# A change to a kernel

A Trainium2 kernel in Tile. Each change is traced through the code before it is run; then its result is given, and at the end why.

## The kernel

This version passes the check below.

~~~python
from contextlib import ExitStack
import concourse.bass as bass
import concourse.tile as tile
from concourse import mybir
from concourse._compat import with_exitstack
F32 = mybir.dt.float32
F32R = mybir.dt.float32r
I32 = mybir.dt.int32
U32 = mybir.dt.uint32
AF = mybir.ActivationFunctionType
ALU = mybir.AluOpType
AX = mybir.AxisListType
PS = bass.MemoryType.PSUM
DR = bass.MemoryType.DRAM
N, D, L, H, DH = 512, 256, 1601, 16, 16
E, HID = 8, 1024
NLT = 13
CH = [(0, 384), (384, 384), (768, 384), (1152, 449)]
LAG = 2
AHEAD = 3
BLK = 256
EPS = 1e-5
@with_exitstack
def gated_xattn_moe(ctx: ExitStack, tc, x, ctxT, g1, g2, wqT, wkT, wvT, woT, rwT, w1, w2, cmat, crow, out):
    nc = tc.nc
    B = x.shape[0]
    T = B * N
    CAP = T
    NROW = E * CAP + BLK
    NBLK = (2 * T + E * (BLK - 1)) // BLK
    def pe(ins):
        tc.keep_in_program_order(ins)
    xnt = nc.dram_tensor("xn_table", (T + 128, D), F32).ap()
    lst = nc.dram_tensor("slot_list", (NROW, 2), I32).ap()
    const = ctx.enter_context(tc.tile_pool(name="const", bufs=1))
    ident = const.tile([128, 128], F32, name="ident")
    nc.sync.dma_start(out=ident, in_=cmat[0])
    upper = const.tile([128, 128], F32, name="upper")
    nc.sync.dma_start(out=upper, in_=cmat[1])
    ones = const.tile([128, 128], F32, name="ones")
    nc.gpsimd.memset(ones, 1.0)
    rows = const.tile([128, 3, 64], F32, name="rows")
    nc.sync.dma_start(out=rows, in_=crow)
    iota8 = rows[:, 0, 0:E]
    ebase = rows[:, 1, 0:E]
    iotab = rows[:, 2, 0:NBLK]
    pidf = rows[:, 0, 63:64]
    mhalf = const.tile([128, 4], F32, name="mhalf")
    nc.gpsimd.memset(mhalf, -0.5)
    tg = const.tile([128, 2], F32, name="tg")
    nc.sync.dma_start(out=tg[:, 0:1], in_=g1.rearrange("(a b) -> a b", a=1).to_broadcast([128, 1]))
    nc.sync.dma_start(out=tg[:, 1:2], in_=g2.rearrange("(a b) -> a b", a=1).to_broadcast([128, 1]))
    nc.scalar.activation(tg, tg, AF.Tanh)
    cum = const.tile([128, E], F32, name="cum")
    nc.gpsimd.memset(cum, 0.0)
    actx = ExitStack()
    w = actx.enter_context(tc.tile_pool(name="w", bufs=1))
    ws = {}
    for nm, src in (("q", wqT), ("k", wkT), ("v", wvT), ("o", woT)):
        t = w.tile([128, 2, D], F32, name="w" + nm)
        nc.sync.dma_start(out=t, in_=src.rearrange("(k p) f -> p k f", p=128))
        ws[nm] = t
    rw = w.tile([128, 2, E], F32, name="rw")
    nc.sync.dma_start(out=rw, in_=rwT.rearrange("(k p) e -> p k e", p=128))
    li = w.tile([128, NROW // 128, 2], I32, name="li")
    nc.gpsimd.memset(li.rearrange("p a c -> p (a c)"), 0)
    nc.vector.tensor_scalar(li[:, :, 0], li[:, :, 0], pidf, float(T), ALU.add, ALU.add)
    nc.sync.dma_start(out=lst.rearrange("(a p) c -> p a c", p=128), in_=li)
    z = w.tile([128, D], F32, name="z")
    nc.gpsimd.memset(z, 0.0)
    nc.sync.dma_start(out=xnt[T:T + 128, :], in_=z)
    nc.sync.dma_start(out=out[T:T + 128, :], in_=z)
    NQ = 4
    qzs = []
    for i in range(NQ):
        t = w.tile([128, 4, N], F32R, name=f"qz{i}")
        nc.vector.memset(t.rearrange("p a n -> p (a n)").bitcast(F32), 0.0)
        qzs.append(t)
    vxs = []
    for i in range(2):
        t = w.tile([128, NLT, H, DH + 1], F32, name=f"vx{i}")
        nc.gpsimd.memset(t[:, :, :, DH], 1.0)
        vxs.append(t)
    NV = LAG + 2
    vps = []
    for i in range(NV):
        t = w.tile([128, 4, 32], F32, name=f"vp{i}")
        nc.gpsimd.memset(t.rearrange("p a n -> p (a n)"), 0.0)
        vps.append(t)
    dpool = actx.enter_context(tc.tile_pool(name="dscr", bufs=2, space=DR))
    cpool = actx.enter_context(tc.tile_pool(name="ctx", bufs=3))
    kstp = actx.enter_context(tc.tile_pool(name="kst", bufs=3))
    ktp = actx.enter_context(tc.tile_pool(name="kt", bufs=4))
    xp = actx.enter_context(tc.tile_pool(name="xp", bufs=1))
    sm = actx.enter_context(tc.tile_pool(name="sm", bufs=4))
    ep = actx.enter_context(tc.tile_pool(name="ep", bufs=LAG + 1))
    sps = actx.enter_context(tc.tile_pool(name="sps", bufs=3, space=PS))
    avp = actx.enter_context(tc.tile_pool(name="avp", bufs=1, space=PS))
    mps = actx.enter_context(tc.tile_pool(name="mps", bufs=1, space=PS))
    KT, QZ, XT = {}, {}, {}
    def misc(name):
        t = mps.tile([128, 512], F32, name=name, tag="misc")
        return t
    def layernorm(src, dst, nm):
        st = sm.tile([128, 4, 6], F32, name="st" + nm, tag="st", bufs=2)
        mv = sm.tile([128, 4, 2], F32, name="mv" + nm, tag="mv", bufs=2)
        for t in range(4):
            nc.vector.bn_stats(st[:, t, :], src[:, t, :])
            nc.vector.bn_aggr(mv[:, t, :], st[:, t, :])
        rs = sm.tile([128, 4], F32, name="rs" + nm, tag="rs", bufs=2)
        nm_ = sm.tile([128, 4], F32, name="nm" + nm, tag="nmn", bufs=2)
        nc.gpsimd.tensor_scalar(rs, mv[:, :, 1], EPS, None, ALU.add)
        nc.gpsimd.tensor_tensor(rs, rs, mhalf, ALU.pow)
        nc.gpsimd.tensor_scalar(nm_, mv[:, :, 0], -1.0, None, ALU.mult)
        for t in range(4):
            nc.gpsimd.tensor_scalar(dst[:, t, :], src[:, t, :], nm_[:, t:t + 1], rs[:, t:t + 1], ALU.add, ALU.mult)
    def transposed(src, dst, k, nm):
        ps = misc(nm)
        for t in range(4):
            pe(nc.tensor.transpose(ps[:, 128 * t:128 * t + 128], src[:, t, 128 * k:128 * k + 128], ident))
        nc.vector.tensor_copy(dst[:, k, :], ps)
    def prep(b):
        xt = xp.tile([128, 4, D], F32, name=f"x{b}", tag="x", bufs=2)
        nc.sync.dma_start(out=xt, in_=x[b].rearrange("(t p) d -> p t d", p=128))
        XT[b] = xt
        cts = []
        for c, (o, n) in enumerate(CH):
            ct = cpool.tile([128, 2, 449], F32, name=f"ct{b}_{c}", tag="ct")
            nc.sync.dma_start(out=ct[:, :, 0:n], in_=ctxT[b].rearrange("(k p) l -> p k l", p=128)[:, :, o:o + n])
            cts.append(ct)
            if c == 2:
                break
        xn = xp.tile([128, 4, D], F32, name=f"xn{b}", tag="xn")
        layernorm(xt, xn, f"a{b}")
        yield
        xnT = xp.tile([128, 2, N], F32, name=f"xnT{b}", tag="xnT")
        for k in range(2):
            transposed(xn, xnT, k, f"tp{b}_{k}")
            yield
        qd = dpool.tile([2, D, N], F32, name=f"qd{b}", tag="qd")
        for m in range(2):
            ps = misc(f"qp{b}_{m}")
            for k in range(2):
                pe(nc.tensor.matmul(ps, ws["q"][:, k, 128 * m:128 * m + 128], xnT[:, k, :], start=k == 0, stop=k == 1))
            qs = kstp.tile([128, 2, N], F32R, name=f"qs{b}_{m}", tag="kst")
            nc.scalar.activation(qs[:, 0, :], ps, AF.Copy, scale=-1.0 / 16.0)
            nc.vector.scalar_tensor_tensor(qs[:, 1, :], ps, -1.0 / 16.0, qs[:, 0, :].bitcast(F32), ALU.mult, ALU.subtract)
            nc.sync.dma_start(out=qd[:, 128 * m:128 * m + 128, :].rearrange("a p n -> p a n"), in_=qs.bitcast(F32))
            yield
        kd = dpool.tile([2, D, L], F32, name=f"kd{b}", tag="kd")
        vx = vxs[b % 2]
        for c, (o, n) in enumerate(CH):
            if c == 3:
                ct = cpool.tile([128, 2, 449], F32, name=f"ct{b}_{c}", tag="ct")
                nc.sync.dma_start(out=ct[:, :, 0:n], in_=ctxT[b].rearrange("(k p) l -> p k l", p=128)[:, :, o:o + n])
                cts.append(ct)
            ct = cts[c]
            for m in range(2):
                ps = misc(f"kp{b}_{c}_{m}")
                for k in range(2):
                    pe(nc.tensor.matmul(ps[:, 0:n], ws["k"][:, k, 128 * m:128 * m + 128], ct[:, k, 0:n], start=k == 0, stop=k == 1))
                ks = kstp.tile([128, 2, N], F32R, name=f"ks{b}_{c}_{m}", tag="kst")
                nc.scalar.copy(ks[:, 0, 0:n], ps[:, 0:n])
                nc.vector.tensor_tensor(ks[:, 1, 0:n], ps[:, 0:n], ks[:, 0, 0:n].bitcast(F32), ALU.subtract)
                nc.sync.dma_start(out=kd[:, 128 * m:128 * m + 128, o:o + n].rearrange("a p l -> p a l"), in_=ks[:, :, 0:n].bitcast(F32))
                yield
            lts = list(range(o // 128, o // 128 + 3)) + ([12] if c == 3 else [])
            for g in range(0, len(lts), 2):
                sub = lts[g:g + 2]
                ps = misc(f"vq{b}_{c}_{g}")
                for i, lt in enumerate(sub):
                    r = min(128, L - 128 * lt)
                    lo = 128 * lt - o
                    for k in range(2):
                        pe(nc.tensor.matmul(ps[0:r, 256 * i:256 * i + 256], ct[:, k, lo:lo + r], ws["v"][:, k, :], start=k == 0, stop=k == 1))
                rr = [min(128, L - 128 * lt) for lt in sub]
                if len(set(rr)) == 1:
                    nc.vector.tensor_copy(vx[0:rr[0], sub[0]:sub[0] + len(sub), :, 0:DH],
                                          ps[0:rr[0], 0:256 * len(sub)].rearrange("p (s h d) -> p s h d", s=len(sub), d=DH))
                else:
                    for i, lt in enumerate(sub):
                        nc.vector.tensor_copy(vx[0:rr[i], lt, :, 0:DH], ps[0:rr[i], 256 * i:256 * i + 256].rearrange("p (h d) -> p h d", d=DH))
                yield
        SRC[b] = (kd, qd)
    SRC = {}
    loaded = set()
    s_done = set()
    def load_heads():
        for b in SRC:
            for hg in range(4):
                if (b, hg) in loaded or (b > 0 and (b - 1, hg) not in s_done):
                    continue
                loaded.add((b, hg))
                kd, qd = SRC[b]
                kt = ktp.tile([128, 2, L], F32R, name=f"kt{b}_{hg}", tag="kt")
                qz = qzs[hg]
                for par in range(2):
                    for r in range(4):
                        p0 = 64 * par + 16 * r
                        s = kd[r // 2, 64 * hg:64 * hg + 64, :].rearrange("(p a d) l -> a d p l", p=2, a=2)[par]
                        nc.sync.dma_start(out=kt[p0:p0 + 16, :, :].bitcast(F32), in_=s)
                        s = qd[r % 2, 64 * hg:64 * hg + 64, :].rearrange("(p a d) n -> a d p n", p=2, a=2)[par]
                        nc.sync.dma_start(out=qz[p0:p0 + 16].rearrange("q (p a) n -> q a p n", a=2)[:, par].bitcast(F32), in_=s)
                KT[b, hg] = kt
                QZ[b, hg] = qz
                if b > 0:
                    return
    AN = {}
    def post_hg(b, hg, avs):
        if hg == 0:
            an = xp.tile([128, 4, D], F32, name=f"an{b}", tag="an")
            AN[b] = an
        ps = misc(f"avt{b}_{hg}")
        for t in range(4):
            pe(nc.tensor.transpose(ps[:, 128 * t:128 * t + 128], avs[:, 128 * t:128 * t + 128], ident))
        v = ps.rearrange("p (t j c) -> p t j c", t=4, j=4)
        rd = sm.tile([128, 4, 4], F32, name=f"rd{b}_{hg}", tag="rd", bufs=2)
        nc.vector.reciprocal(rd, v[:, :, :, DH])
        nc.vector.tensor_tensor(AN[b][:, :, 64 * hg:64 * hg + 64].rearrange("p t (j d) -> p t j d", d=DH), v[:, :, :, 0:DH],
                                rd.unsqueeze(3).to_broadcast([128, 4, 4, DH]), ALU.mult)
        yield
        if hg == 3:
            yield from post(b)
    def post(b):
        an, xt = AN[b], XT[b]
        anT = xp.tile([128, 2, N], F32, name=f"anT{b}", tag="xnT2")
        for k in range(2):
            transposed(an, anT, k, f"at{b}_{k}")
            yield
        x1 = xp.tile([128, 4, D], F32, name=f"x1{b}", tag="x1")
        for g in range(2):
            ps = misc(f"op{b}_{g}")
            for i in range(2):
                t = 2 * g + i
                for k in range(2):
                    pe(nc.tensor.matmul(ps[:, 256 * i:256 * i + 256], anT[:, k, 128 * t:128 * t + 128], ws["o"][:, k, :], start=k == 0, stop=k == 1))
            nc.vector.scalar_tensor_tensor(x1[:, 2 * g:2 * g + 2, :].rearrange("p a d -> p (a d)"), ps, tg[:, 0:1],
                                           xt[:, 2 * g:2 * g + 2, :].rearrange("p a d -> p (a d)"), ALU.mult, ALU.add)
            yield
        nc.sync.dma_start(out=out[N * b:N * b + N, :].rearrange("(t p) d -> p t d", p=128), in_=x1)
        xn = xp.tile([128, 4, D], F32, name=f"xm{b}", tag="an")
        layernorm(x1, xn, f"f{b}")
        nc.sync.dma_start(out=xnt[N * b:N * b + N, :].rearrange("(t p) d -> p t d", p=128), in_=xn)
        yield
        xnT = xp.tile([128, 2, N], F32, name=f"xmT{b}", tag="xnT2")
        for k in range(2):
            transposed(xn, xnT, k, f"xt{b}_{k}")
            yield
        ps = misc(f"lg{b}")
        for t in range(4):
            for k in range(2):
                pe(nc.tensor.matmul(ps[:, E * t:E * t + E], xnT[:, k, 128 * t:128 * t + 128], rw[:, k, :], start=k == 0, stop=k == 1))
        lg = sm.tile([128, 4, E], F32, name=f"lgs{b}", tag="lg", bufs=2)
        nc.vector.tensor_copy(lg.rearrange("p t e -> p (t e)"), ps[:, 0:4 * E])
        yield
        mx = sm.tile([128, 4, 8], F32, name=f"mx{b}", tag="mx", bufs=2)
        ix = sm.tile([128, 4, 8], U32, name=f"ix{b}", tag="ix", bufs=2)
        for t in range(4):
            nc.vector.max(mx[:, t, :], lg[:, t, :])
            nc.vector.max_index(ix[:, t, :], mx[:, t, :], lg[:, t, :])
        ixf = sm.tile([128, 2, 4], F32, name=f"ixf{b}", tag="ixf", bufs=2)
        nc.vector.tensor_copy(ixf, ix[:, :, 0:2].rearrange("p t k -> p k t"))
        oh = sm.tile([128, 2, 4, E], F32, name=f"oh{b}", tag="oh", bufs=2)
        for k in range(2):
            nc.vector.tensor_tensor(oh[:, k], iota8.unsqueeze(1).to_broadcast([128, 4, E]),
                                    ixf[:, k, :].unsqueeze(2).to_broadcast([128, 4, E]), ALU.is_equal)
        ms = sm.tile([128, 4, E], F32, name=f"ms{b}", tag="ms", bufs=2)
        nc.gpsimd.tensor_tensor(ms, oh[:, 0], oh[:, 1], ALU.add)
        cs = sm.tile([128, 4, E], F32, name=f"cs{b}", tag="cs", bufs=2)
        for t in range(4):
            nc.gpsimd.tensor_copy(cs[:, t, :], cum)
            nc.gpsimd.tensor_tensor(cum, cum, ms[:, t, :], ALU.add)
        yield
        ps = misc(f"rk{b}")
        for t in range(4):
            pe(nc.tensor.matmul(ps[:, E * t:E * t + E], upper, ms[:, t, :], start=True, stop=False))
            pe(nc.tensor.matmul(ps[:, E * t:E * t + E], ones, cs[:, t, :], start=False, stop=True))
        rk = sm.tile([128, 4, E], F32, name=f"rks{b}", tag="rk", bufs=2)
        nc.vector.tensor_tensor(rk, ps[:, 0:4 * E].rearrange("p (t e) -> p t e", e=E), ebase.unsqueeze(1).to_broadcast([128, 4, E]), ALU.add)
        yield
        for k in range(2):
            nc.gpsimd.tensor_tensor(oh[:, k], oh[:, k], rk, ALU.mult)
        df = sm.tile([128, 2, 4], F32, name=f"df{b}", tag="df", bufs=2)
        nc.vector.tensor_reduce(df, oh, AX.X, ALU.add)
        di = sm.tile([128, 8], I32, name=f"di{b}", tag="di", bufs=2)
        nc.vector.tensor_copy(di, df.rearrange("p k t -> p (k t)"))
        ee = sm.tile([128, 4], F32, name=f"ee{b}", tag="ee", bufs=2)
        nc.gpsimd.tensor_tensor(ee, mx[:, :, 1], mx[:, :, 0], ALU.subtract)
        nc.scalar.activation(ee, ee, AF.Exp)
        wt = sm.tile([128, 2, 4], F32, name=f"wt{b}", tag="wt", bufs=2)
        nc.gpsimd.tensor_scalar(wt[:, 0, :], ee, 1.0, None, ALU.add)
        nc.vector.reciprocal(wt[:, 0, :], wt[:, 0, :])
        nc.gpsimd.tensor_tensor(wt[:, 1, :], ee, wt[:, 0, :], ALU.mult)
        en = sm.tile([128, 8, 2], I32, name=f"en{b}", tag="en", bufs=2)
        nc.gpsimd.tensor_scalar(en[:, :, 1].bitcast(F32), wt.rearrange("p k t -> p (k t)"), tg[:, 1:2], None, ALU.mult)
        for t in range(4):
            nc.gpsimd.tensor_scalar(en[:, t::4, 0], pidf.to_broadcast([128, 2]), float(N * b + 128 * t), None, ALU.add)
        for i in range(8):
            nc.gpsimd.indirect_dma_start(out=lst, out_offset=bass.IndirectOffsetOnAxis(di[:, i:i + 1], 0),
                                         in_=en[:, i, :], in_offset=None, bounds_check=NROW - 1, oob_is_err=False)
            if i % 2:
                yield
    def run_all(g):
        for _ in g:
            pass
    work = []
    def step(n=1):
        for _ in range(n):
            while work:
                try:
                    next(work[0])
                    break
                except StopIteration:
                    work.pop(0)
    run_all(prep(0))
    load_heads()
    its = [(b, hg, lt) for b in range(B) for hg in range(4) for lt in range(NLT)]
    NP = 2 * len(its)
    S, ET = {}, {}
    av = [None]
    def rows_of(lt):
        return min(128, L - 128 * lt)
    def emit_s(p):
        if p >= NP:
            return
        b, hg, lt = its[p // 2]
        pr = p % 2
        r = rows_of(lt)
        s = sps.tile([128, 2, N], F32, name=f"s{p}", tag="s")
        S[p] = s
        for h in range(2):
            pe(nc.tensor.matmul(s[0:r, h, :], KT[b, hg][:, pr, 128 * lt:128 * lt + r], QZ[b, hg][:, 2 * pr + h, :], start=True, stop=True))
        if lt == NLT - 1 and pr == 1:
            s_done.add((b, hg))
    def emit_av(it):
        if it < 0 or it >= len(its):
            return
        b, hg, lt = its[it]
        r = rows_of(lt)
        if lt == 0:
            a = avp.tile([128, N], F32, name=f"av{it}", tag="av")
            av[0] = a
        for j in range(4):
            pe(nc.tensor.matmul(av[0][32 * j:32 * j + 32, :], vps[it % NV][0:r, j, :], ET[it][0:r, j, :], start=lt == 0, stop=lt == NLT - 1))
        del ET[it]
        if lt == NLT - 1:
            avs = sm.tile([128, N], F32, name=f"avs{it}", tag="avs", bufs=2)
            nc.scalar.copy(avs, av[0])
            work.insert(0, post_hg(b, hg, avs))
    for p in range(AHEAD):
        emit_s(p)
    for p in range(NP + 2 * LAG):
        it, pr = p // 2, p % 2
        if p < NP:
            b, hg, lt = its[it]
            r = rows_of(lt)
            if hg == 0 and lt == 0 and pr == 0 and b + 1 < B:
                work.append(prep(b + 1))
            if pr == 0:
                e = ep.tile([128, 4, N], F32, name=f"e{it}", tag="e")
                ET[it] = e
                rc = sm.tile([128, 4], F32, name=f"rc{it}", tag="rc")
            s = S.pop(p)
            nm = sm.tile([128, 2], F32, name=f"nm{p}", tag="nm")
            nc.vector.tensor_reduce(nm[0:r], s[0:r], AX.X, ALU.min)
            for h in range(2):
                j = 2 * pr + h
                nc.scalar.activation(ET[it][0:r, j, :], s[0:r, h, :], AF.Exp, bias=nm[0:r, h:h + 1], scale=-1.0, accum_out=rc[0:r, j:j + 1])
            if pr == 1:
                nc.vector.reciprocal(rc[0:r], rc[0:r])
                nc.gpsimd.tensor_tensor(vps[it % NV][0:r, :, 0:DH + 1], vxs[b % 2][0:r, lt, 4 * hg:4 * hg + 4, :],
                                        rc[0:r].unsqueeze(2).to_broadcast([r, 4, DH + 1]), ALU.mult)
        emit_s(p + AHEAD)
        if pr == 0:
            emit_av(it - LAG)
        else:
            step()
            load_heads()
    while work:
        step()
    actx.close()
    fctx = ExitStack()
    fc = fctx.enter_context(tc.tile_pool(name="fc", bufs=1))
    wp = fctx.enter_context(tc.tile_pool(name="fw", bufs=2))
    fp = fctx.enter_context(tc.tile_pool(name="fp", bufs=2))
    tps = fctx.enter_context(tc.tile_pool(name="tps", bufs=2, space=PS))
    hps = fctx.enter_context(tc.tile_pool(name="hps", bufs=3, space=PS))
    yps = fctx.enter_context(tc.tile_pool(name="yps", bufs=2, space=PS))
    ps = tps.tile([128, 512], F32, name="cnt", tag="t")
    pe(nc.tensor.matmul(ps[:, 0:E], ones, cum, start=True, stop=True))
    ci = fc.tile([128, E], I32, name="ci")
    nc.vector.tensor_scalar(ci, ps[:, 0:E], float(BLK - 1), None, ALU.add)
    nc.vector.tensor_scalar(ci, ci, 8, None, ALU.arith_shift_right)
    nb = fc.tile([128, E], F32, name="nb")
    nc.vector.tensor_copy(nb, ci)
    cb = fc.tile([128, E], F32, name="cb")
    nc.vector.tensor_copy(cb[:, 0:1], nb[:, 0:1])
    for e in range(1, E):
        nc.vector.tensor_tensor(cb[:, e:e + 1], cb[:, e - 1:e], nb[:, e:e + 1], ALU.add)
    be = fc.tile([128, NBLK], F32, name="be")
    bs = fc.tile([128, NBLK], F32, name="bs")
    tmp = fc.tile([128, NBLK], F32, name="tmp")
    nc.vector.memset(be, 0.0)
    nc.vector.memset(bs, 0.0)
    for e in range(E):
        nc.vector.tensor_scalar(tmp, iotab, cb[:, e:e + 1], None, ALU.is_ge)
        nc.vector.tensor_tensor(be, be, tmp, ALU.add)
        nc.vector.scalar_tensor_tensor(bs, tmp, nb[:, e:e + 1], bs, ALU.mult, ALU.add)
    nc.vector.tensor_tensor(bs, iotab, bs, ALU.subtract)
    nc.vector.tensor_scalar(bs, bs, float(BLK), None, ALU.mult)
    nc.vector.scalar_tensor_tensor(bs, be, float(CAP), bs, ALU.mult, ALU.add)
    bi = fc.tile([128, 2, NBLK], I32, name="bi")
    nc.vector.tensor_scalar(bi[:, 0, :], bs, float(E * CAP), None, ALU.min)
    nc.vector.tensor_scalar(bi[:, 1, :], be, float(E - 1), None, ALU.min)
    st = {}
    sp_last = [None]
    def pin_sp(n0):
        for ins in list(nc.cur_bb.bb.instructions)[n0:]:
            if ins.engine == mybir.EngineType.SP:
                if sp_last[0] is not None:
                    tc.add_manual_dep(ins, sp_last[0], mybir.DependencyInfo(mybir.DependencyClass.NoSync, mybir.DependencyReason.DATA), reason="order")
                sp_last[0] = ins.name
    def load(i):
        n0 = len(nc.cur_bb.bb.instructions)
        row = nc.sync.value_load(bi[0:1, 0, i:i + 1], min_val=0, max_val=E * CAP)
        ex = nc.sync.value_load(bi[0:1, 1, i:i + 1], min_val=0, max_val=E - 1)
        ids = fp.tile([128, 2, 2], I32, name=f"ids{i}", tag="ids", bufs=4)
        nc.sync.dma_start(out=ids, in_=lst[bass.DynSlice(row, BLK), :].rearrange("(s p) c -> p s c", p=128))
        wa = wp.tile([128, 2, HID], F32, name=f"wa{i}", tag="wa")
        nc.sync.dma_start(out=wa, in_=w1[bass.DynSlice(ex, 1), :, :].rearrange("o (k p) h -> p (o k) h", p=128))
        wb = wp.tile([128, 8, D], F32, name=f"wb{i}", tag="wb")
        nc.sync.dma_start(out=wb, in_=w2[bass.DynSlice(ex, 1), :, :].rearrange("o (k p) h -> p (o k) h", p=128))
        pin_sp(n0)
        xr = fp.tile([128, 2, D], F32, name=f"xr{i}", tag="xr")
        for s in range(2):
            nc.gpsimd.indirect_dma_start(out=xr[:, s, :], out_offset=None, in_=xnt, in_offset=bass.IndirectOffsetOnAxis(ids[:, s, 0:1], 0),
                                         bounds_check=T + 127, oob_is_err=False)
        was = wp.tile([128, 2, 2, HID], F32R, name=f"was{i}", tag="was")
        wbs = wp.tile([128, 2, 8, D], F32R, name=f"wbs{i}", tag="wbs")
        for src, dst in ((wa.rearrange("p k h -> p (k h)"), was.rearrange("p a k h -> p a (k h)")),
                         (wb.rearrange("p k h -> p (k h)"), wbs.rearrange("p a k h -> p a (k h)"))):
            nc.scalar.copy(dst[:, 0, :], src)
            nc.gpsimd.tensor_tensor(dst[:, 1, :], src, dst[:, 0, :].bitcast(F32), ALU.subtract)
        st[i] = (ids, xr, was, wbs)
    def xpose(i):
        ids, xr, was, wbs = st[i]
        ps = tps.tile([128, 512], F32, name=f"xps{i}", tag="t")
        for k in range(2):
            for s in range(2):
                pe(nc.tensor.transpose(ps[:, 256 * k + 128 * s:256 * k + 128 * s + 128], xr[:, s, 128 * k:128 * k + 128], ident))
        xs = fp.tile([128, 2, 2, BLK], F32R, name=f"xs{i}", tag="xs")
        nc.vector.tensor_copy(xs[:, 0].rearrange("p k n -> p (k n)"), ps)
        nc.vector.tensor_tensor(xs[:, 1].rearrange("p k n -> p (k n)"), ps, xs[:, 0].rearrange("p k n -> p (k n)").bitcast(F32), ALU.subtract)
        st[i] = (ids, xs, was, wbs)
    def gemm1(i):
        ids, xs, was, wbs = st[i]
        hs = fp.tile([128, 2, 8, BLK], F32R, name=f"hs{i}", tag="hs")
        for g in range(4):
            ps = hps.tile([128, 2, BLK], F32, name=f"hp{i}_{g}", tag="h")
            for u in range(2):
                m = 2 * g + u
                n = 0
                for k in range(2):
                    for a, c in ((0, 0), (0, 1), (1, 0)):
                        pe(nc.tensor.matmul(ps[:, u, :], was[:, a, k, 128 * m:128 * m + 128], xs[:, c, k, :], start=n == 0, stop=n == 5))
                        n += 1
            gl = fp.tile([128, 2, BLK], F32, name=f"gl{i}_{g}", tag="gl", bufs=3)
            nc.scalar.activation(gl, ps, AF.Gelu)
            nc.vector.tensor_copy(hs[:, 0, 2 * g:2 * g + 2, :], gl)
            nc.vector.tensor_tensor(hs[:, 1, 2 * g:2 * g + 2, :], gl, hs[:, 0, 2 * g:2 * g + 2, :].bitcast(F32), ALU.subtract)
        st[i] = (ids, hs, wbs)
    def gemm2(i):
        ids, hs, wbs = st.pop(i)
        ps = yps.tile([128, 2, D], F32, name=f"yp{i}", tag="y")
        ys = fp.tile([128, 2, D], F32, name=f"ys{i}", tag="ys")
        for s in range(2):
            n = 0
            for k in range(8):
                for a, c in ((0, 0), (0, 1), (1, 0)):
                    pe(nc.tensor.matmul(ps[:, s, :], hs[:, a, k, 128 * s:128 * s + 128], wbs[:, c, k, :], start=n == 0, stop=n == 23))
                    n += 1
            nc.vector.tensor_scalar(ys[:, s, :], ps[:, s, :], ids[:, s, 1:2].bitcast(F32), None, ALU.mult)
            nc.gpsimd.indirect_dma_start(out=out, out_offset=bass.IndirectOffsetOnAxis(ids[:, s, 0:1], 0), in_=ys[:, s, :], in_offset=None,
                                         bounds_check=T + 127, oob_is_err=True, compute_op=ALU.add)
    load(0)
    xpose(0)
    load(1)
    gemm1(0)
    for i in range(NBLK):
        if i + 1 < NBLK:
            xpose(i + 1)
            gemm1(i + 1)
        gemm2(i)
        if i + 2 < NBLK:
            load(i + 2)
    fctx.close()
_INS = ["x", "ctx_1024", "g_xattn", "g_ffn", "L0_xattn_Wq", "L0_xattn_Wk", "L0_xattn_Wv", "L0_xattn_Wo", "L0_ffn_router_w", "L0_ffn_w1", "L0_ffn_w2"]
def _layout(inputs):
    import numpy as np
    c = np.ascontiguousarray
    B = inputs["x"].shape[0]
    a = {
        "x": c(inputs["x"]),
        "ctxT": c(np.transpose(inputs["ctx_1024"], (0, 2, 1))),
        "g1": c(inputs["g_xattn"]),
        "g2": c(inputs["g_ffn"]),
        "wqT": c(np.transpose(inputs["L0_xattn_Wq"])),
        "wkT": c(np.transpose(inputs["L0_xattn_Wk"])),
        "wvT": c(np.transpose(inputs["L0_xattn_Wv"])),
        "woT": c(np.transpose(inputs["L0_xattn_Wo"])),
        "rwT": c(np.transpose(inputs["L0_ffn_router_w"])),
        "w1": c(inputs["L0_ffn_w1"]),
        "w2": c(inputs["L0_ffn_w2"]),
    }
    cm = np.zeros((2, 128, 128), np.float32)
    cm[0] = np.eye(128)
    cm[1] = np.triu(np.ones((128, 128)), 1)
    cr = np.zeros((128, 3, 64), np.float32)
    cr[:, 0, 0:E] = np.arange(E)
    cr[:, 0, 63] = np.arange(128)
    cr[:, 1, 0:E] = np.arange(E) * (B * N)
    cr[:, 2, :] = np.arange(64)
    a["cmat"], a["crow"] = cm, cr
    return a
def kernel(**inputs):
    import numpy as np
    import concourse.bacc as bacc
    from concourse.bass_utils import run_bass_kernel_spmd
    arrays = _layout({k: np.asarray(inputs[k]) for k in _INS})
    B = arrays["x"].shape[0]
    nc = bacc.Bacc("TRN2", target_bir_lowering=False, num_devices=1)
    args = [nc.dram_tensor(k, a.shape, mybir.dt.from_np(a.dtype), kind="ExternalInput").ap() for k, a in arrays.items()]
    o = nc.dram_tensor("out", (B * N + 128, D), F32, kind="ExternalOutput").ap()
    with tile.TileContext(nc) as tc:
        gated_xattn_moe(tc, *args, o)
    r = run_bass_kernel_spmd(nc, [arrays], core_ids=[0])
    return r.results[0]["out"][:B * N].reshape(B, N, D)
~~~

## The check

Each version is built for the chip and then run in the instruction-level simulator with its race detector on. The run must end, and the outputs must be finite and agree with the reference within bounds. A version can fail by a data race, a semaphore race, a deadlock, NaN or inf, wrong values, a read of memory that it has not written, or a refusal by the build. The simulator fills memory that was never written with NaN and refuses most reads of bytes that still belong to an earlier tile. Tile gives a tile its slot at its first write; tiles of one tag take their slots in the order in which the code first writes them, while other ready work may be reordered; a deadlock over slots is found when the kernel is built.

## Change 1, to the kernel above

~~~diff
--- before.py
+++ after.py
@@ -89,7 +89,7 @@
         vps.append(t)
     dpool = actx.enter_context(tc.tile_pool(name="dscr", bufs=2, space=DR))
     cpool = actx.enter_context(tc.tile_pool(name="ctx", bufs=3))
-    kstp = actx.enter_context(tc.tile_pool(name="kst", bufs=3))
+    kstp = actx.enter_context(tc.tile_pool(name="kst", bufs=2))
     ktp = actx.enter_context(tc.tile_pool(name="kt", bufs=4))
     xp = actx.enter_context(tc.tile_pool(name="xp", bufs=1))
     sm = actx.enter_context(tc.tile_pool(name="sm", bufs=4))
@@ -119,6 +119,9 @@
         for t in range(4):
             pe(nc.tensor.transpose(ps[:, 128 * t:128 * t + 128], src[:, t, 128 * k:128 * k + 128], ident))
         nc.vector.tensor_copy(dst[:, k, :], ps)
+    def split(src, dst, n):
+        nc.gpsimd.tensor_scalar(dst[:, 0, 0:n], src[:, 0:n], 1.0, 0.0, ALU.mult, ALU.add)
+        nc.gpsimd.tensor_tensor(dst[:, 1, 0:n], src[:, 0:n], dst[:, 0, 0:n].bitcast(F32), ALU.subtract)
     def prep(b):
         xt = xp.tile([128, 4, D], F32, name=f"x{b}", tag="x", bufs=2)
         nc.sync.dma_start(out=xt, in_=x[b].rearrange("(t p) d -> p t d", p=128))
@@ -142,11 +145,14 @@
             ps = misc(f"qp{b}_{m}")
             for k in range(2):
                 pe(nc.tensor.matmul(ps, ws["q"][:, k, 128 * m:128 * m + 128], xnT[:, k, :], start=k == 0, stop=k == 1))
+                if k == 0:
+                    yield 0.9
+            qr = kstp.tile([128, N], F32, name=f"qr{b}_{m}", tag="kraw", bufs=2)
+            nc.scalar.activation(qr, ps, AF.Copy, scale=-1.0 / 16.0)
             qs = kstp.tile([128, 2, N], F32R, name=f"qs{b}_{m}", tag="kst")
-            nc.scalar.activation(qs[:, 0, :], ps, AF.Copy, scale=-1.0 / 16.0)
-            nc.vector.scalar_tensor_tensor(qs[:, 1, :], ps, -1.0 / 16.0, qs[:, 0, :].bitcast(F32), ALU.mult, ALU.subtract)
+            split(qr, qs, N)
             nc.sync.dma_start(out=qd[:, 128 * m:128 * m + 128, :].rearrange("a p n -> p a n"), in_=qs.bitcast(F32))
-            yield
+            yield 0.9
         kd = dpool.tile([2, D, L], F32, name=f"kd{b}", tag="kd")
         vx = vxs[b % 2]
         for c, (o, n) in enumerate(CH):
@@ -159,11 +165,14 @@
                 ps = misc(f"kp{b}_{c}_{m}")
                 for k in range(2):
                     pe(nc.tensor.matmul(ps[:, 0:n], ws["k"][:, k, 128 * m:128 * m + 128], ct[:, k, 0:n], start=k == 0, stop=k == 1))
+                    if k == 0:
+                        yield 0.7
+                kr = kstp.tile([128, N], F32, name=f"kr{b}_{c}_{m}", tag="kraw", bufs=2)
+                nc.scalar.copy(kr[:, 0:n], ps[:, 0:n])
                 ks = kstp.tile([128, 2, N], F32R, name=f"ks{b}_{c}_{m}", tag="kst")
-                nc.scalar.copy(ks[:, 0, 0:n], ps[:, 0:n])
-                nc.vector.tensor_tensor(ks[:, 1, 0:n], ps[:, 0:n], ks[:, 0, 0:n].bitcast(F32), ALU.subtract)
+                split(kr, ks, n)
                 nc.sync.dma_start(out=kd[:, 128 * m:128 * m + 128, o:o + n].rearrange("a p l -> p a l"), in_=ks[:, :, 0:n].bitcast(F32))
-                yield
+                yield 0.7
             lts = list(range(o // 128, o // 128 + 3)) + ([12] if c == 3 else [])
             for g in range(0, len(lts), 2):
                 sub = lts[g:g + 2]
@@ -173,6 +182,8 @@
                     lo = 128 * lt - o
                     for k in range(2):
                         pe(nc.tensor.matmul(ps[0:r, 256 * i:256 * i + 256], ct[:, k, lo:lo + r], ws["v"][:, k, :], start=k == 0, stop=k == 1))
+                    if i == 0 and len(sub) > 1:
+                        yield 0.9
                 rr = [min(128, L - 128 * lt) for lt in sub]
                 if len(set(rr)) == 1:
                     nc.vector.tensor_copy(vx[0:rr[0], sub[0]:sub[0] + len(sub), :, 0:DH],
@@ -180,7 +191,7 @@
                 else:
                     for i, lt in enumerate(sub):
                         nc.vector.tensor_copy(vx[0:rr[i], lt, :, 0:DH], ps[0:rr[i], 256 * i:256 * i + 256].rearrange("p (h d) -> p h d", d=DH))
-                yield
+                yield 0.9
         SRC[b] = (kd, qd)
     SRC = {}
     loaded = set()
@@ -206,6 +217,7 @@
                 if b > 0:
                     return
     AN = {}
+    scattered = [False]
     def post_hg(b, hg, avs):
         if hg == 0:
             an = xp.tile([128, 4, D], F32, name=f"an{b}", tag="an")
@@ -234,9 +246,11 @@
                 t = 2 * g + i
                 for k in range(2):
                     pe(nc.tensor.matmul(ps[:, 256 * i:256 * i + 256], anT[:, k, 128 * t:128 * t + 128], ws["o"][:, k, :], start=k == 0, stop=k == 1))
+                if i == 0:
+                    yield 0.9
             nc.vector.scalar_tensor_tensor(x1[:, 2 * g:2 * g + 2, :].rearrange("p a d -> p (a d)"), ps, tg[:, 0:1],
                                            xt[:, 2 * g:2 * g + 2, :].rearrange("p a d -> p (a d)"), ALU.mult, ALU.add)
-            yield
+            yield 0.9
         nc.sync.dma_start(out=out[N * b:N * b + N, :].rearrange("(t p) d -> p t d", p=128), in_=x1)
         xn = xp.tile([128, 4, D], F32, name=f"xm{b}", tag="an")
         layernorm(x1, xn, f"f{b}")
@@ -296,22 +310,26 @@
         for t in range(4):
             nc.gpsimd.tensor_scalar(en[:, t::4, 0], pidf.to_broadcast([128, 2]), float(N * b + 128 * t), None, ALU.add)
         for i in range(8):
-            nc.gpsimd.indirect_dma_start(out=lst, out_offset=bass.IndirectOffsetOnAxis(di[:, i:i + 1], 0),
-                                         in_=en[:, i, :], in_offset=None, bounds_check=NROW - 1, oob_is_err=False)
-            if i % 2:
-                yield
+            sc = nc.gpsimd.indirect_dma_start(out=lst, out_offset=bass.IndirectOffsetOnAxis(di[:, i:i + 1], 0),
+                                              in_=en[:, i, :], in_offset=None, bounds_check=NROW - 1, oob_is_err=False)
+            if scattered[0]:
+                tc.declare_no_dep(sc.ins, group="slots", reason="every row of the list is written by one scatter")
+            tc.add_to_no_dep_group("slots", sc.ins)
+            scattered[0] = True
+            yield 0.3
     def run_all(g):
         for _ in g:
             pass
     work = []
-    def step(n=1):
-        for _ in range(n):
-            while work:
-                try:
-                    next(work[0])
-                    break
-                except StopIteration:
-                    work.pop(0)
+    credit = [0.0]
+    def step():
+        credit[0] = min(credit[0] + 0.85, 1.5)
+        while work and credit[0] > 0:
+            try:
+                c = next(work[0])
+                credit[0] -= 0.45 if c is None else c
+            except StopIteration:
+                work.pop(0)
     run_all(prep(0))
     load_heads()
     its = [(b, hg, lt) for b in range(B) for hg in range(4) for lt in range(NLT)]
~~~

### Trace

1. The hunks in order.
- `kstp` goes from 3 to 2 slots for tag "kst".
- New helper `split`: two GpSimd ops, SBUF to SBUF, writing halves 0 and 1 of an F32R tile.
- Q projection: a `yield` after the k=0 matmul into `ps` (tag "misc"); new tile `qr` (tag "kraw", bufs=2); `split(qr, qs, N)`.
- K projection: the same, with `kr` and `split(kr, ks, n)`.
- V projection: a `yield` after i=0, with `ps` half written.
- `scattered` flag.
- `post`: a `yield` after i=0 of the output projection.
- Scatters to `lst`: no-dep group "slots", a `yield` after each.
- `step`: credit-based; it can advance zero, one or several generator steps.

2. Operands of `split`. `qr` and `kr` are SBUF tiles written by ScalarE from `ps` before `split` reads them, over the same columns `0:n`. GpSimd touches no PSUM. The output dtype F32R on GpSimd already occurs in `load`, at `nc.gpsimd.tensor_tensor(dst[:, 1, :], ...)`. The `tensor_scalar` form with an F32R output is new, and the Trainium skill does not say whether it rounds. If it does not round, half 1 is 0 and accuracy may drop, which gives a possible value fault late in the run. The second op reads what the first wrote on the same partitions, and Tile tracks that read-after-write on `qs`/`ks`.

3. Space. Before: 3 × 2×512×4 = 12288 B per partition. After: 2 × 4096 + 2 × 2048 = 12288 B. There is no growth. Each "kst" or "kraw" tile is written and drained without a `yield` in between, so two slots cannot form a cycle.

4. PSUM slots. `mps` has `bufs=1`, so all "misc" tiles share one bank: `sps` takes 3×2 = 6 banks, `avp` 1 and `mps` 1, total 8. A misc tile releases only after its last access. In the passing code each `misc(...)` tile is written and copied out before the `yield`, so every tile is finished in trace order before the next one is opened. Now a generator can pause with an open misc tile: after `start=True` on qp/kp, or after i=0 on vq/op.

5. What can run during such a pause? `emit_av` does `work.insert(0, post_hg(b, hg, avs))`, placing it ahead of a paused `prep(b + 1)`. The first step of `post_hg` runs `ps = misc(f"avt{b}_{hg}")` and four `pe(nc.tensor.transpose(...))`. `pe` calls `tc.keep_in_program_order`, so PE order is trace order. Suppose prep is paused with tile X open:
- The avt transposes need the single slot, so they wait for the release of X.
- The release of X needs X's remaining matmuls and its copy.
- Those matmuls come later in trace order and are pinned behind the avt transposes on PE.

That is a cycle over a slot, which the build finds. The open question is whether an insertion actually lands on an open pause.

6. Timing for b=0. `prep(0)` runs under `run_all` with no interleaving. `prep(1)` is appended at p=0, which needs B ≥ 2; the batch size is not printed. `step()` runs at odd p, so step n is at p=2n−1. The insertion for hg=0 comes from `emit_av(12)` at it=14, p=28, after step 14 (p=27). The insertion for hg=1 comes at it=25+2=27, p=54, after step 27.

7. Costs in `prep(1)`, in order:
- y1, layernorm: .45. y2 and y3, transposes: .45 each.
- Q: y4 .9 open, y5 .9, y6 .9 open, y7 .9.
- Chunk c=0: y8 .7 open, y9 .7, y10 .7 open, y11 .7. V group [0,1]: y12 .9 open, y13 .9. Group [2]: y14 .9.
- Chunk c=1: y15 .7 open, y16 .7, y17 open, y18, y19 .9 open, y20, y21.
- Chunk c=2: y22 .7 open, and onward in the same pattern.

8. Credit by step, adding .85 each time, with the cap of 1.5 not reached.
- s1: .85 → y1 .40 → y2 −.05.
- s2: .80 → y3 .35 → y4 −.55.
- s3: .30 → y5 −.60.
- s4: .25 → y6 −.65.
- s5: .20 → y7 −.70.
- s6: .15 → y8 −.55.
- s7: .30 → y9 −.40.
- s8: .45 → y10 −.25.
- s9: .60 → y11 −.10.
- s10: .75 → y12 −.15.
- s11: .70 → y13 −.20.
- s12: .65 → y14 −.25.
- s13: .60 → y15 −.10.
- s14: .75 → y16 .05 → y17 −.65.

The margin .05 at s14 is far above float rounding, so `credit[0] > 0` holds and y17 runs. Check by totals: 14 × .85 = 11.9. Cost through y16 is 1.35 + 3.6 + 2.8 + 2.7 + 1.4 = 11.85, which is below 11.9.

9. y17 is the `if k == 0: yield 0.7` inside `kp1_1_1`. That tile has had its first write, `start=True`, and holds the misc slot. At p=28 `post_hg(0, 0, avs)` goes to the front of `work`. At s15 (p=29) the credit is .20, so it runs and traces the transposes into `avt0_0`. It yields at −.25. At s16 the credit is .60; `post_hg` ends through StopIteration and prep resumes with the k=1 matmul into `kp1_1_1`, then `nc.scalar.copy(kr[:, 0:n], ps[:, 0:n])`.

10. The cycle with these names:
- The `avt0_0` transposes wait for the release of `kp1_1_1`.
- That release waits for the k=1 matmul and the ScalarE copy.
- The k=1 matmul is pinned after the `avt0_0` transposes by `pe`.

No second misc slot exists and no line reorders these PE instructions. The deadlock is certain for B ≥ 2 and appears at build time.

11. The no-dep group. The first scatter keeps its dependency on the init DMA of `lst` from `li`. Later scatters declare no dependency on the group. The code of `declare_no_dep` is not printed, so whether they still wait on the init write cannot be settled. Rows are unique by rank: `upper`·ms plus `ones`·cs plus `ebase`. A race on `lst` is possible, but only at run time, after the build.

12. The pause in `post` after i=0 on `op{b}_{g}` can meet a later insertion in the same way. It comes after the event in step 9 and changes nothing in the ranking.

13. Forecast. The slot cycle between `kp1_1_1` and `avt0_0` follows from the fixed trace order and is met when the kernel is built, ahead of the possible race on `lst` and the possible rounding issue in `split`. It depends on B ≥ 2, which the batch-pipelined code implies. A deadlock is expected.

Verdict before the run: it deadlocks (chance of passing: 6 in 100).

### Result

The version deadlocked.

~~~text
DeadlockException: Deadlock detected!
Tile x2_1838 (needed by I-1839, InstDMACopy from kernel.py::127) is waiting for a slot of tag 'x' of pool 'xp' (bufs=2); all of that tag's slots are held by x0_144, x1_417.
Tile avt0_0_825 (needed by I-826, InstMatmult from kernel.py::227) is waiting for a slot of tag 'misc' of pool 'mps' (bufs=1); all of that tag's slots are held by kp1_1_1_798.
Tile e16_863 (needed by I-867, InstActivation from kernel.py::386) is waiting for a slot of tag 'e' of pool 'ep' (bufs=3); all of that tag's slots are held by e13_769, e14_800, e15_833.
Tile ct2_0_1840 (needed by I-1841, InstDMACopy from kernel.py::132) is waiting for a slot of tag 'ct' of pool 'ctx' (bufs=3); all of that tag's slots are held by ct1_1_421, ct1_2_423, ct1_3_1121.
If the tiles on a line above must be live at the same time, raise bufs= for their tag or give some of them another tag.
  line 552, in kernel: with tile.TileContext(nc) as tc:
~~~

## Trying a fix

Steps 9 and 10 found it: avt0_0_825 waits for the one misc slot, held by kp1_1_1_798. The repair closes an open tile before insertion. The x2_1838 line exposes another premature trace: prep(2)'s pinned transposes can precede post(0), which releases x0_144; delay that append too.

~~~diff
--- before.py
+++ after.py
@@ -120,4 +120,9 @@
             pe(nc.tensor.transpose(ps[:, 128 * t:128 * t + 128], src[:, t, 128 * k:128 * k + 128], ident))
         nc.vector.tensor_copy(dst[:, k, :], ps)
+    held = [False]
+    def pause(c):
+        held[0] = True
+        yield c
+        held[0] = False
     def split(src, dst, n):
         nc.gpsimd.tensor_scalar(dst[:, 0, 0:n], src[:, 0:n], 1.0, 0.0, ALU.mult, ALU.add)
@@ -147,5 +152,5 @@
                 pe(nc.tensor.matmul(ps, ws["q"][:, k, 128 * m:128 * m + 128], xnT[:, k, :], start=k == 0, stop=k == 1))
                 if k == 0:
-                    yield 0.9
+                    yield from pause(0.9)
             qr = kstp.tile([128, N], F32, name=f"qr{b}_{m}", tag="kraw", bufs=2)
             nc.scalar.activation(qr, ps, AF.Copy, scale=-1.0 / 16.0)
@@ -167,5 +172,5 @@
                     pe(nc.tensor.matmul(ps[:, 0:n], ws["k"][:, k, 128 * m:128 * m + 128], ct[:, k, 0:n], start=k == 0, stop=k == 1))
                     if k == 0:
-                        yield 0.7
+                        yield from pause(0.7)
                 kr = kstp.tile([128, N], F32, name=f"kr{b}_{c}_{m}", tag="kraw", bufs=2)
                 nc.scalar.copy(kr[:, 0:n], ps[:, 0:n])
@@ -184,5 +189,5 @@
                         pe(nc.tensor.matmul(ps[0:r, 256 * i:256 * i + 256], ct[:, k, lo:lo + r], ws["v"][:, k, :], start=k == 0, stop=k == 1))
                     if i == 0 and len(sub) > 1:
-                        yield 0.9
+                        yield from pause(0.9)
                 rr = [min(128, L - 128 * lt) for lt in sub]
                 if len(set(rr)) == 1:
@@ -248,5 +253,5 @@
                     pe(nc.tensor.matmul(ps[:, 256 * i:256 * i + 256], anT[:, k, 128 * t:128 * t + 128], ws["o"][:, k, :], start=k == 0, stop=k == 1))
                 if i == 0:
-                    yield 0.9
+                    yield from pause(0.9)
             nc.vector.scalar_tensor_tensor(x1[:, 2 * g:2 * g + 2, :].rearrange("p a d -> p (a d)"), ps, tg[:, 0:1],
                                            xt[:, 2 * g:2 * g + 2, :].rearrange("p a d -> p (a d)"), ALU.mult, ALU.add)
@@ -365,4 +370,6 @@
             avs = sm.tile([128, N], F32, name=f"avs{it}", tag="avs", bufs=2)
             nc.scalar.copy(avs, av[0])
+            while held[0]:
+                credit[0] -= next(work[0])
             work.insert(0, post_hg(b, hg, avs))
     for p in range(AHEAD):
@@ -373,5 +380,5 @@
             b, hg, lt = its[it]
             r = rows_of(lt)
-            if hg == 0 and lt == 0 and pr == 0 and b + 1 < B:
+            if hg == 0 and lt == LAG - 1 and pr == 0 and b + 1 < B:
                 work.append(prep(b + 1))
             if pr == 0:
~~~

Each paused tile is finished and copied before insertion. At p=105, saved credit 1.5 would trace prep(2) through its PE transposes; appending at lt=1 puts post(0) first at p=106. Batch 1 then costs about 39.25 against 42.3 credits before its successor's heads are needed. No slots are added. The scatter group and GpSimd rounding into F32R remain hidden risks, but success is more likely than not. Chance of passing: 80 in 100.

The patched version passed the check.

The run confirms that the two mends together close the message's slot waits; the patched version was not run on a chip. It cures the fault for the check, since an open tile is closed before `work.insert`. It gives up `post_hg` between those halves and starts each `prep(b + 1)` one iteration of `its` later. No run tested the delayed append alone, so its need rests on the recount in the forecast. The `x2_1838` line alone does not show that second fault: the first one already blocks `post(0)`, and with it the release of `x0_144`.

## Why change 1 failed

The rule comes from the code and the message: on an engine held in order, the instructions that the release of a one-slot tile still needs must be traced before the first write of the next tile of its tag. The passing kernel has the same `work.insert` and `bufs=1`; there every misc tile was read out before its `yield`.

The second fault has a rule for tags with several slots. Instructions that depend on a new tile may not be traced, on an engine held in order, ahead of those that release the tile whose slot it needs. Before the change, `step` advanced one `yield` per call. The first call of a batch therefore took `prep(b + 1)` only through its load and layernorm, which trace nothing on TensorE, and `post_hg` of the last head group was inserted before the next call. The credit removed that protection, since one call can now advance a generator several times.

On a chip. The build stops while the instructions are being ordered, so no program exists and nothing reaches a chip.

The trace in hindsight. Steps 8 to 10 decided the case. Step 6 rested on an unprinted batch size; `x2_1838` shows B ≥ 3. The trace followed the credit only through batch 0's first insertion, so it did not reach the saved credit of 1.5 at p=105, where `prep(2)` runs on into its transposes. Step 12 is false in saying that the pause on `op{b}_{g}` can meet a later insertion: `post` passes both of those pauses within about 7 steps of its own insertion at the front of `work`, and the next insertion comes 13 steps after that one. In the patched version that pause goes through the same `pause`, which is harmless there. `split` and the "slots" group are unchanged there, and the check passed: no race on `lst` was found and the values stayed within bounds. That does not settle how `tensor_scalar` rounds into F32R, nor what the unprinted `declare_no_dep` keeps of the wait on the init write.

To carry over. When a change adds a `yield` between the first write and the last read of a tile whose tag has one slot, check whether the scheduler can switch to another generator that opens the same tag on an engine held in trace order. Run the step counts by hand to see whether an insertion lands on that pause. When a step can also advance a generator several times, check how far a new generator runs before the one that frees its slots is inserted.
